# A change to a kernel

A Trainium2 kernel in raw Bass. Each change is traced through the code before it is run; then its result is given, and at the end why.

## The inputs

From the reference program:

~~~python
kernel_name = 'mk_xattn_ffn_d2_seqx_r4_28ab5e'
~~~

The reference program's inputs, by name, type and shape:

~~~text
x: float32 [4, 512, 256]
ctx_1024: float32 [4, 512, 256]
L0_xattn_Wq: float32 [256, 256]
L0_xattn_bq: float32 [256]
L0_xattn_Wk: float32 [256, 256]
L0_xattn_bk: float32 [256]
L0_xattn_Wv: float32 [256, 256]
L0_xattn_bv: float32 [256]
L0_xattn_Er: float32 [512, 16]
L0_ffn_ln1_w: float32 [256]
L0_ffn_ln1_b: float32 [256]
L0_ffn_ln2_w: float32 [256]
L0_ffn_ln2_b: float32 [256]
L0_ffn_Wqkv: float32 [256, 768]
L0_ffn_bqkv: float32 [768]
L0_ffn_Wo: float32 [256, 256]
L0_ffn_bo: float32 [256]
L0_ffn_gate_W: float32 [256, 8]
L0_ffn_fc1_w: float32 [8, 1024, 256]
L0_ffn_fc1_b: float32 [8, 1024]
L0_ffn_fc2_w: float32 [8, 256, 1024]
L0_ffn_fc2_b: float32 [8, 256]
L1_xattn_Wq: float32 [256, 16, 64]
L1_xattn_bq: float32 [16, 64]
L1_xattn_Wk: float32 [256, 16, 64]
L1_xattn_bk: float32 [16, 64]
L1_xattn_Wv: float32 [256, 16, 64]
L1_xattn_bv: float32 [16, 64]
L1_xattn_Wo: float32 [16, 64, 256]
L1_xattn_bo: float32 [256]
L1_ffn_router_w: float32 [16, 256]
L1_ffn_router_b: float32 [16]
L1_ffn_expert_w: float32 [16, 256, 256]
~~~

## The kernel

This version passes the check below. Parts that the changes do not touch are left out, as marked.

~~~python
from contextlib import ExitStack
import concourse.bass as bass
from concourse import mybir
ALU = mybir.AluOpType
ACT = mybir.ActivationFunctionType
AX = mybir.AxisListType
F32 = mybir.dt.float32
F32R = mybir.dt.float32r
BF16 = mybir.dt.bfloat16
I32 = mybir.dt.int32
P = 128
D = 256
DK = D // P
B, S = 4, 512
T = B * S
TB = T // P
RT = S // P
# ... lines 18 to 24 left out
HP = H1 // 2
# ... lines 26 to 55 left out
for _n in range(B + 3):
    T_USES += [("t", _n, _k) for _k in range(DK) if _n < B]
    T_USES += [("w", 2 * (_n - 1) + _i) for _i in range(2) if 0 <= _n - 1 < B]
    T_USES += [("i",)] * (_n == 1)
    T_USES += [("n", _n - 2, _k) for _k in range(DK) if 0 <= _n - 2 < B]
    T_USES += [("g", _n - 3)] * (_n >= 3)
T_USES += [("g", B - 1)] * (("g", B - 1) not in T_USES)
T_AT = {use: i for i, use in enumerate(T_USES)}
NTB = 4
MIX_FIRST = [0, 1, 2, 3, 4, 5, 6, 8, 9, 10, 11, 7, 12, 13, 14, 15]
def sums_order(order):
    sums = [(order[0], 0)]
    for before, tb in zip(order, order[1:]):
        sums += [(tb, 0), (before, 1)]
    return sums + [(order[-1], 1)]
SUMS0 = sums_order(MIX_FIRST)
def head_of(g, j):
    return g // 2 * 2 * HQ + 2 * j + g % 2
def columns_of(g):
    return slice(g // 2 * P, g // 2 * P + P), slice(DH0 * (g % 2), DH0 * (g % 2) + DH0)
NUA = RT * HQ // 2
A_USES = [("l", 0), ("l", 1), ("q", 0), ("k", 0), ("q", 1)] + [("v", _t) for _t in range(RT)] + [("l", 2), ("l", 3)]
for _n in range(NJ + 1):
    A_USES += [("k", (_n + 1) // 2)] * (_n % 2 == 1 and _n + 1 < NJ)
    A_USES += [("h", _n // 2 - 3)] * (_n in (8, 12, 16))
    A_USES += [("q", (_n + 4) // 2)] * (_n % 2 == 0 and _n + 4 < NJ)
    A_USES += [("h", (_n - 7) // 2)] * (_n in (7, 11, 15))
    A_USES += [("v", _n + RT)] * (_n < TB - RT)
    A_USES += [("l", _i) for _i in range(4, TB // 2)] * (_n == 0)
    A_USES += [("p", _n - 1), ("o", _n - 1)] * (_n >= 1)
A_AT = {use: i for i, use in enumerate(A_USES)}
A_W = {use: i for i, use in enumerate([_u for _u in A_USES if _u[0] != "p"])}
A_GROUPS, A_UPTO, A_BY = [], [], {"act": 0, "dve": 0}
for _t in range(NJ * NUA):
    _r, _pr = divmod(_t % NUA, 2)
    for _js in ([(0, 1)] if _r < 2 else [(0,), (1,)]):
        _who = "act" if (_r, _pr) == (3, 0) else "dve"
        A_BY[_who] += 1
        A_GROUPS.append((_t, _js, _who, A_BY[_who]))
    A_UPTO.append(len(A_GROUPS))
A_DONE = {}
for _t, _js, _who, _k in A_GROUPS:
    A_DONE.setdefault((_t // 2), {})[_who] = _k
NC1 = B * HP
NST = NC1 * RT
VG, NV1 = 4, 6
def _v_chunks(s):
    m, r = divmod(s, RT)
    if m == 0:
        return [r] if r else []
    if s < NST and r == 2 and m % VG in (2, 3) and m // VG + 1 < NC1 // VG:
        return [RT * (m // VG + 1) + m % VG - 2]
# ... lines 108 to 123 stand in the diff
COLS = {}
_at = 0
for _name, _n in [("bq0", 2), ("bk0", 2), ("ln1w", 2), ("ln1b", 2), ("ln2w", 2), ("ln2b", 2), ("bqkv", 6),
                  ("bq1", HP), ("bk1", HP)]:
    COLS[_name] = _at
    _at += _n
NCOLS = _at
def build(nc, A, out):
    with ExitStack() as ctx:
        sem = lambda name: ctx.enter_context(nc.semaphore(name))
        base = nc.sbuf_base + 31 & ~31
        at = [base]
        def region(nbytes):
            o = at[0]
            at[0] += nbytes + 31 & ~31
            assert at[0] <= nc.sbuf_usable_end, at[0]
            return o
        def place(name, shape, dt, o=None):
            n = 1
            for s in shape[1:]:
                n *= s
            nbytes = n * (2 if dt == BF16 else 4)
            return nc.alloc_sbuf_tensor_at(name, shape, dt, offset=region(nbytes) if o is None else o)
        KB = 1024
        X = place("X", [P, TB, D], F32)
        rQB = region(32 * KB)
        rKT = region(16 * KB)
        rR1 = region(32 * KB)
        NT = place("NT", [P, DK, T], F32)
        rVE = region(TB * H0 * VW0 * 4)
        rPT = region(28 * KB)
        rPb = region(8 * KB)
        rW0 = region(6 * KB)
        rWF = region(8 * KB)
        rQS = region(8 * KB)
        rnrm = region(4 * KB)
        nrm = place("nrm", [P, 4, D], F32, rnrm)
        VE = place("VE", [P, TB, H0, VW0], F32, rVE)
        Hs = place("Hs", [P, TB, D], F32, rKT)
        ON = place("ON", [P, TB, D], F32, rR1 + 16 * KB)
        EN = [place(f"EN{r}", [P, HQ, P * r + P], F32, rQB + KB * r * (r + 1)) for r in range(RT)]
        OSa = [place(f"OSa{i}", [P, S], F32, rQB + 20 * KB + 2 * KB * i) for i in range(2)]
        QPa = [place(f"QPa{i}", [P, S], F32, rQB + 24 * KB + 2 * KB * i) for i in range(3)]
        CTA = place("CTA", [P, DK, T], F32, rKT)
        SR = [place(f"SR{r}", [P, HQ, P * r + P], F32, rR1 + KB * r * (r + 1)) for r in range(RT)]
        SN = [place(f"SN{i}", [P, S], F32, rR1 + 20 * KB + 2 * KB * i) for i in range(6)]
        PTa = [[place(f"PTa{i}_{r}", [P, HQ, P * r + P], F32, rPT + 20 * KB * i + KB * r * (r + 1)) for r in range(RT)]
               for i in range(2)]
# ... lines 172 to 236 left out
        O1T = [place("O1T0", [P, HP, S], F32, rPT), place("O1T1", [P, HP, S], F32, rVE)]
# ... lines 238 to 274 left out
        PS = [PD[i // 2][:, i % 2, :] for i in range(8)]
        SB, TRA = PS[2:5], PS[5:7]
        TR1, OUT1, GB = PS[4:6], PS[6], PS[7]
        STB, MB = PS[4:7], PS[7]
        HQ8 = P // HQ
        xs = nc.dram_tensor("tokens_normalised", (T, D), F32, kind="Internal").ap()
        ys = nc.dram_tensor("pair_outputs", (NT0 * P, D), F32, kind="Internal").ap()
        rel = [[nc.dram_tensor(f"rel{i}_{r}", (P, HQ * (P * r + P)), F32, kind="Internal").ap() for r in range(RT)]
# ... lines 283 to 334 left out
        c_pv = sem("c_pv")
        c_ot = sem("c_out_copied")
# ... lines 337 to 384 left out
        def _(sp):
# ... lines 386 to 490 left out
            sp.wait_ge(c_gr, G_AT["v", NC1 // VG * RT - 1] + 1)
            for k in range(DK):
                sp.dma_start(WE0[:, :, k], mixture_weights(0, 2, k)).then_inc(ld["we0"], 16)
            sp.wait_ge(c_pv, NC1 - 1)
            for k in range(DK):
                sp.dma_start(WE[:, 2:E1 // 2, k], mixture_weights(2, E1 // 2, k)).then_inc(ld["we1"], 16)
            sp.wait_ge(c_pv, NC1)
# ... lines 498 to 505 left out
        def _(pool):
# ... lines 507 to 576 left out
            for x in range(2):
                pool.wait_ge(s_hi, B + x)
                pool.wait_ge(c_gr, G_AT["n", 2 * (B - 1) + x] + 1)
# ... lines 580 to 583 left out
        def _(pe):
# ... lines 585 to 604 left out
            def rel_scores_a(n, r):
# ... lines 606 to 608 left out
                elif q >= 2:
# ... lines 610 to 798 left out
            def other_f(use):
# ... lines 800 to 803 left out
                elif use[0] == "h":
# ... lines 805 to 975 left out
            def bank1(use):
                if G_AT[use]:
                    pe.wait_ge(c_gr, G_AT[use])
                return GB
            def keys_c(m):
                b, p = divmod(m, HP)
                if m == 0:
                    pe.wait_ge(ld["wk1"], 16)
                    pe.wait_ge(ld["ctx1_0"], 16)
                if m == HP:
                    pe.wait_ge(ld["ctx1"], 16)
                project(bank1(("k", m)), lambda k: W1[:, 1, k, p * P:p * P + P], lambda k: CT1[:, k, b * S:b * S + S], S)\
                    .then_inc(c_gw, 1)
            def queries_c(m):
                b, p = divmod(m, HP)
                if m == 0:
                    pe.wait_ge(ld["wq1"], 16)
                project(bank1(("q", m)), lambda k: W1[:, 0, k, p * P:p * P + P], lambda k: NT[:, k, b * S:b * S + S], S)\
                    .then_inc(c_gw, 1)
            def values_to_bank(i):
                g, c = divmod(i, RT)
                b, p = divmod(g * VG, HP)
                if i == 0:
                    pe.wait_ge(ld["wv1"], 16)
                if b == 1 and p == 0:
                    pe.wait_ge(ld["ctx1"], 16)
                project(bank1(("v", i)), lambda k: CT1[:, k, b * S + c * P:b * S + c * P + P],
                        lambda k: W1[:, 2, k, p * P:p * P + VG * P], VG * P).then_inc(c_gw, 1)
            def project_out(i):
                b, q = divmod(i, RT)
                pe.wait_ge(c_ot, HP * (b + 1))
                if i == 0:
                    pe.wait_ge(ld["wo1"], 16)
                bank = bank1(("o", i))
                for p in range(HP):
                    last = mm(bank[:, 0:D], O1T[b % 2][:, p, q * P:q * P + P], WO1[:, p, :], start=(p == 0),
                              stop=(p == HP - 1))
                last.then_inc(c_gw, 1)
            def scores_c(s):
                m, r = divmod(s, RT)
                if r == 0:
                    pe.wait_ge(c_gr, G_AT["q", m] + 1)
                if s >= 2:
                    pe.wait_ge(c_ex, s - 1)
                for j in range(2):
                    o = DH1 * j
                    last = mm(PD[s % 2][:, j, :], Q1[m % 2][o:o + DH1, r * P:r * P + P], K1[m % 2][o:o + DH1, :],
                              start=True, stop=True)
                last.then_inc(c_nat, 1)
            def transposes_c(s):
                pe.wait_ge(c_nm, s + 1)
                for j in range(2):
                    if s:
                        pe.wait_ge(c_ptd if j else c_pta, s)
                    for c in range(RT):
                        last = nc.tensor.transpose(TR1[j][:, c * P:c * P + P], P1[s % 4][:, j, c * P:c * P + P], idf[:])
                    last.then_inc(c_tr, 1)
            def values_c(i):
                m, c = divmod(i, RT)
                if c == 0:
                    pe.wait_ge(c_pta, RT * m + RT)
                    pe.wait_ge(c_ptd, RT * m + RT)
                    if m:
                        pe.wait_ge(c_ot, m)
                chunk = m // VG * RT + c
                if m % VG == 0:
                    pe.wait_ge(c_gr, G_AT["v", chunk] + 1)
                for j in range(2):
                    o = DH1 * j
                    last = mm(OUT1[o:o + DH1, :], V1[chunk % NV1][:, m % VG, o:o + DH1], PT1[m % 2][:, j, c, :], start=(c == 0),
                              stop=(c == RT - 1), skip_group_check=True)
                if c == RT - 1:
                    last.then_inc(c_pv, 1)
            def tokens_c(t, use, i):
                bank1((use, i))
                pe.wait_ge(ln_sem[t]["nrm"], 2 * i + 2)
                for k in range(DK):
                    for x in range(2):
                        last = nc.tensor.transpose(GB[:, (2 * k + x) * P:(2 * k + x + 1) * P],
                                                   nrm[:, (2 * i + x) % 4, k * P:k * P + P], idf[:])
                last.then_inc(c_gw, 1)
            def logits_d(b):
                bank1(("g", b))
                for q in range(RT):
                    tb = b * RT + q
                    for k in range(DK):
                        last = mm(GB[:, q * E1:q * E1 + E1], NT[:, k, tb * P:tb * P + P], RW[:, k, :], start=(k == 0),
                                  stop=(k == DK - 1), skip_group_check=True)
                last.then_inc(c_gw, 1)
            def experts_d(i, tb):
                b, q = divmod(tb, RT)
                t = slice(q * P, q * P + P)
                parts = [(NThi[b], WEhi), (NThi[b], WElo), (NTlo[b], WEhi)]
                for n, (x, w) in enumerate(parts):
                    for k in range(DK):
                        last = mm(PS[tb % 8][:].rearrange("p (e n) -> p e n", e=2), x[:, k, t], w[i][:, :, k, :], start=(n + k == 0),
                                  stop=(n + k == len(parts) + DK - 2))
                last.then_inc(s_y1, 1)
            def first_turn(tb):
                pe.wait_ge(s_ws, 1)
                pe.wait_ge(s_lo, tb // RT + 1 if tb < 14 else B + 1)
                if tb < 4:
                    pe.wait_ge(c_ex, NST - 1 if tb < 2 else NST)
                elif tb < 6:
                    pe.wait_ge(c_ptd if tb == 5 else c_pta, NST)
                elif tb == 6:
                    pe.wait_ge(c_ot, NC1)
                elif tb == 7:
                    pe.wait_ge(c_gr, N_G)
                else:
                    pe.wait_ge(s_m1, SUMS0.index((tb - 8, 1)) + 1)
                experts_d(0, tb)
            keys_c(0)
            values_to_bank(0)
# ... lines 1090 to 1119 stand in the diff
                    first_turn(1)
                if s == NST + 5:
                    first_turn(2)
                if s == AT_OUT[0]:
                    first_turn(3)
                if s == AT_OUT[1]:
                    first_turn(4)
                if s == AT_OUT[2]:
                    first_turn(5)
                if s == AT_OUT[3]:
                    first_turn(6)
                    first_turn(8)
                if s == AT_OUT[4]:
                    first_turn(9)
                if s == AT_OUT[5]:
                    first_turn(10)
                    first_turn(11)
            first_turn(7)
            for tb in range(12, TB):
                first_turn(tb)
            def turn(eq, i):
                pe.wait_ge(s_ws, eq * 2 + i + 1)
                for tb in range(TB):
                    if tb >= 8:
                        read = (2 * eq + i) * (2 * TB) + SUMS.index((tb - 8, 1)) + 1
                    elif isinstance(eq, int):
                        read = SUMS0.index((tb + 8, 1)) + 1
                    else:
                        read = (2 * eq + i - 1) * (2 * TB) + SUMS.index((tb + 8, 1)) + 1
                    pe.wait_ge(s_m1, read)
                    experts_d(i, tb)
            turn(0, 1)
            with pe.Fori(1, E1 // 4) as eq:
                for i in range(2):
                    turn(eq, i)
        @block.scalar
        def _(act):
            af = nc.scalar.activation
            act.wait_ge(s_eps, 2)
            def sqrt_a(i, tb0, tb1):
                act.wait_ge(ln_sem[0]["var"], i + 1)
                af(sd[:, tb0:tb1], mv[:, tb0:tb1, 1], ACT.Sqrt, bias=eps_c[:, 0:1]).then_inc(ln_sem[0]["sd"], 1)
            def tokens_a(i):
                act.wait_ge(a_mw, A_W["l", i] + 1)
                af(NT[:, :, 2 * i * P:2 * (i + 1) * P], MB[:].rearrange("p (k t) -> p k t", k=DK), ACT.Copy).then_inc(a_mr, 1)
            def rel_copy_first(n, r):
                q, w = n * RT + r, P * r + P
                act.wait_ge(a_e, q + 1)
                to = PTa[1][r] if n else EN[r]
                af(to[:, 0:2, :], PD[2 * q % 3][:, :, 0:w], ACT.Copy).then_inc(a_en, 1)
            def queries_a(m):
                act.wait_ge(a_mw, A_W["q", m] + 1)
                af(QPa[m % 3][:], MB[:], ACT.Identity, scale=DH0 ** -0.5, bias=bq0s[:, m % 2:m % 2 + 1])\
                    .then_inc(a_mr, 1)
            def keys_a(m):
                act.wait_ge(a_mw, A_W["k", m] + 1)
                for e in range(2):
                    last = af(Ka[(2 * m + e) % 3][:], MB[:], ACT.Identity, scale=hmask[:, e:e + 1],
                              bias=bpad[:, e, 2 + m % 2:3 + m % 2])
                last.then_inc(a_mr, 1)
            def rel_copy(n, u):
# ... lines 1181 to 1186 left out
                af(EN[r][:, h:h + 2, :], PD[0][:, :, 0:P * r + P], ACT.Copy).then_inc(a_en, 1)
            def exp_a(n, u):
                w, ku = P * (u // 2) + P, n * NSU + 2 * u
                for i in range(2):
                    act.wait_ge(a_tt, ku + i + 1)
                    sn = SN[(ku + i) % 6][:, 0:w]
                    af(sn, sn, ACT.Exp, bias=nm[:, (ku + i) % 16:(ku + i) % 16 + 1], scale=-1.0).then_inc(a_ex, 1)
            def weights_a(t):
                n, u = divmod(t, NUA)
                r, pr = divmod(u, 2)
                for i in range(A_UPTO[t - 1] if t else 0, A_UPTO[t]):
                    _, js, who, _ = A_GROUPS[i]
                    if who == "act":
# ... lines 1200 to 1205 left out
                        af(PTa[n % 2][r][:, j:j + len(js), :], TRA[i % 2][:, 0:len(js) * (r + 1) * P], ACT.Copy)\
                            .then_inc(a_pt[who], 1)
            def copy_out_a(n):
# ... lines 1209 to 1211 left out
                af(OSa[n % 2][:], MB[:], ACT.Copy).then_inc(a_mr, 1)
            def sqrt_h(b):
                act.wait_ge(ln_sem["h"]["var"], b + 1)
                t = slice(RT * b, RT * b + RT)
                af(sdh[:, 0, t], mv[:, t, 1], ACT.Sqrt, bias=eps_c[:, 0:1])
                af(sdh[:, 1, t], mv[:, t, 1], ACT.Sqrt, scale=1.0 + LN_EPS, bias=eps2_c[:, 0:1])\
                    .then_inc(ln_sem["h"]["sd"], 1)
            def tokens_h(i):
                for k in range(DK):
                    w, bcol = COLS["ln1w"] + k, COLS["ln1b"] + k
                    last = af(NT[:, k, 2 * i * P:2 * (i + 1) * P], MB[:, 2 * k * P:2 * (k + 1) * P], ACT.Identity,
# ... lines 1223 to 1227 left out
            def keys_h(bank, b, half):
                for e in range(2):
                    last = af(KP[:, 2 * half + e, b * S:b * S + S], bank[:], ACT.Identity, scale=hmask[:, e:e + 1],
                              bias=bpad[:, e, 14 + half:15 + half])
                return last
            def queries_h(bank, m):
                half = m % 2
                for e in range(2):
                    last = af(QP[(2 * m + e) % 4][:], bank[:], ACT.Identity, scale=hmask[:, e:e + 1],
# ... lines 1237 to 1295 left out
            def exp_f(s):
# ... lines 1297 to 1301 left out
                for x in range(2):
                    af(PTf[n % 2][c][:, 2 * pr + x, :], STB[(2 * s + x) % 3][:, 0:S - c * P], ACT.Exp, scale=DH0 ** -0.5)\
                        .then_inc(f_ex, 1)
            def copy_out(n):
# ... lines 1306 to 1308 left out
                af(OS[n % 2][:], MB[:], ACT.Copy).then_inc(f_mr, 1)
# ... lines 1310 to 1325 left out
            def attended_t(b, k):
                bank = t_written(act, ("t", b, k))
                af(NT[:, k, b * S:b * S + S], bank[:], ACT.Copy).then_inc(t_read(("t", b, k)), 1)
            def sqrt_t(b):
                act.wait_ge(ln_sem[2]["var"], b + 1)
                t = slice(RT * b, RT * b + RT)
                af(sd[:, t], mv[:, t, 1], ACT.Sqrt, bias=eps_c[:, 0:1]).then_inc(ln_sem[2]["sd"], 1)
            def normalised_t(b):
                bank = t_written(act, ("n", b, 0))
                w, bcol = COLS["ln2w"], COLS["ln2b"]
                af(NT[:, 0, b * S:b * S + S], bank[:], ACT.Identity, scale=cols[:, w:w + 1], bias=cols[:, bcol:bcol + 1])\
# ... lines 1337 to 1345 left out
            def tokens(j):
                act.wait_ge(s_e["xt"], j + 1)
                for k in range(DK):
                    w, bcol = COLS["ln2w"] + k, COLS["ln2b"] + k
                    last = af(xT[:, k, :], PS[0][:, k * P:k * P + P], ACT.Identity, scale=cols[:, w:w + 1],
                              bias=cols[:, bcol:bcol + 1])
                last.then_inc(s_e["xT"], 1)
            def moe0_tile(j, s, last=False):
# ... lines 1354 to 1358 left out
                for f in range(FK):
                    if f % 4 == 0:
                        act.wait_ge(s_e["f"], 2 * j + 1 + f // 4)
                    ins = af(hT[s][:, f, :], PS[1 + 2 * s + f // 4][:, f % 4 * P:f % 4 * P + P], ACT.Gelu,
# ... lines 1363 to 1369 left out
                    moe0_tile(2 * jp + s, s)
            moe0_tile(NT0 - 3, 0)
            moe0_tile(NT0 - 2, 1)
            moe0_tile(NT0 - 1, 0, last=True)
            act.wait_ge(s_rt["in0"], 1)
            af(lg2[:, :, 0:E0], lg2[:, :, 0:E0], ACT.Exp).then_inc(s_rt["exp0"], 1)
            def keys_c(m):
                act.wait_ge(c_gw, G_AT["k", m] + 1)
                c = COLS["bk1"] + m % HP
                af(K1[m % 2][:], GB[:], ACT.Identity, bias=cols[:, c:c + 1]).then_inc(c_gr, 1)
            def exp_c(s):
                act.wait_ge(c_max, s + 1)
                if s >= 4:
                    act.wait_ge(c_tr, 2 * s - 6)
                    act.wait_ge(c_rc, s - 3)
                for j in range(2):
                    last = af(P1[s % 4][:, j, :], PD[s % 2][:, j, :], ACT.Exp, bias=nm1[:, s % 4, j:j + 1],
                              accum_out=sm1[:, s % 4, j:j + 1])
                last.then_inc(c_ex, 1)
            def weights_c(s):
                m, r = divmod(s, RT)
                act.wait_ge(c_tr, 2 * s + 1)
                if r == 0 and m >= 2:
                    act.wait_ge(c_pv, m - 1)
                af(PT1[m % 2][:, 0, :, r * P:r * P + P], TR1[0][:].rearrange("p (c q) -> p c q", c=RT), ACT.Copy)\
                    .then_inc(c_pta, 1)
            def sqrt_c(t, b):
                act.wait_ge(ln_sem[t]["var"], b + 1)
                tb = slice(RT * b, RT * b + RT)
                af(sd[:, tb], mv[:, tb, 1], ACT.Sqrt, bias=eps_c[:, 0:1]).then_inc(ln_sem[t]["sd"], 1)
            def tokens_c(i):
                act.wait_ge(c_gw, G_AT["m", i] + 1)
                af(NT[:, :, 2 * i * P:2 * (i + 1) * P], GB[:].rearrange("p (k t) -> p k t", k=DK), ACT.Copy).then_inc(c_gr, 1)
            def tokens_d(i):
                act.wait_ge(c_gw, G_AT["n", i] + 1)
                bank = GB[:].rearrange("p (k t) -> p k t", k=DK)
                if i >= 2 * (B - 1):
                    x = i % 2
                    af(NThi[B - 1][:, :, 2 * P * x:2 * P * (x + 1)], bank, ACT.Copy).then_inc(s_hi, 1)
                af(NT[:, :, 2 * i * P:2 * (i + 1) * P], bank, ACT.Copy).then_inc(c_gr, 1)
            def high_part(b):
                act.wait_ge(c_gw, G_AT["q", NC1 - 1] + 1)
                act.wait_ge(c_gr, G_AT["n", 2 * b + 1] + 1)
                af(NThi[b][:], NT[:, :, b * S:b * S + S], ACT.Copy).then_inc(s_hi, 1)
            def router_exp(i, t0, t1):
                act.wait_ge(s_rt["in1"], i + 1)
                af(lg2[:, t0:t1, 0:E1], lg2[:, t0:t1, 0:E1], ACT.Exp).then_inc(s_rt["exp1"], 1)
            keys_c(0)
# ... lines 1418 to 1446 stand in the diff
        @block.vector
        def _(dve):
            v = nc.vector
            done = [0]
            def link(ins):
                done[0] += 1
                ins.then_inc(chain, 1)
                dve.wait_ge(chain, done[0])
            v.memset(VE[:, :, :, DH0:VW0], 1.0).then_inc(s_init, 1)
            v.memset(lg[:], LOW).then_inc(s_init, 1)
            def stats_a(tb0, tb1):
                for tb in range(tb0, tb1):
                    last = v.bn_stats(st[:, tb, :], X[:, tb])
                link(last)
                for tb in range(tb0, tb1):
                    last = v.bn_aggr(mv[:, tb, :], st[:, tb, :])
                last.then_inc(ln_sem[0]["var"], 1)
            def rstd_a(i, tb0, tb1):
                dve.wait_ge(ln_sem[0]["sd"], i + 1)
                link(v.reciprocal(rstd[:, tb0:tb1], sd[:, tb0:tb1]))
            def normalise_a(i):
                if i >= 2:
                    dve.wait_ge(a_mw, A_W["l", i - 2] + 1)
                for tb in (2 * i, 2 * i + 1):
                    v.tensor_scalar(nrm[:, tb % 4], X[:, tb], mv[:, tb, 0:1], rstd[:, tb:tb + 1], ALU.subtract, ALU.mult)\
                        .then_inc(ln_sem[0]["nrm"], 1)
            def rel_copy_first(n, r):
                q, w = n * RT + r, P * r + P
                dve.wait_ge(a_e, q + 1)
                to = PTa[1][r] if n else EN[r]
                v.tensor_copy(to[:, 2:4, :], PD[(2 * q + 1) % 3][:, :, 0:w]).then_inc(a_end, 1)
            dve.wait_ge(ld["x0"], 16)
            dve.wait_ge(s_init, 2)
            stats_a(0, RT)
            dve.wait_ge(ld["const"], 32)
            link(v.tensor_reduce(hmask[:], idf[:].rearrange("p (j e d) -> p e j d", e=2, j=HQ), AX.XY, ALU.add))
            v.tensor_scalar(bq0s[:], cols[:, COLS["bq0"]:COLS["bq0"] + 2], DH0 ** -0.5, None, ALU.mult).then_inc(s_bp, 1)
            for e in range(2):
                last = v.tensor_scalar(bpad[:, e, :], cols[:, 0:16], hmask[:, e:e + 1], None, ALU.mult)
            link(last)
            for e in range(2):
                v.tensor_scalar(bpad[:, e, 14:16], bpad[:, e, 14:16], hmask[:, e:e + 1], -1.0, ALU.add, ALU.add)                    .then_inc(s_bp, 1)
            rstd_a(0, 0, RT)
            normalise_a(0)
            normalise_a(1)
            dve.wait_ge(ld["x1"], 16)
            stats_a(RT, TB)
            for r in range(RT):
# ... lines 1495 to 1823 left out
            def normalise_c0(i):
# ... lines 1825 to 1828 left out
                if b:
                    dve.wait_ge(c_gw, G_AT["m", i - 2] + 1)
# ... lines 1831 to 1833 left out
            def queries_c(m):
                dve.wait_ge(c_gw, G_AT["q", m] + 1)
                c = COLS["bq1"] + m % HP
                v.tensor_scalar(Q1[m % 2][:], GB[:], cols[:, c:c + 1], DH1 ** -0.5, ALU.add, ALU.mult).then_inc(c_gr, 1)
            def values_c(i):
                dve.wait_ge(c_gw, G_AT["v", i] + 1)
                p = i // RT * VG % HP
                v.tensor_tensor(V1[i % NV1][:], GB[:].rearrange("p (g d) -> p g d", g=VG),
                                rows1[:, p * P:p * P + VG * P].rearrange("p (g d) -> p g d", g=VG), ALU.add).then_inc(c_gr, 1)
            def negmax_c(s):
                dve.wait_ge(c_nat, s + 1)
                if s >= 4:
                    dve.wait_ge(c_ex, s - 3)
                v.tensor_reduce(nm1[:, s % 4, :], PD[s % 2][:], AX.X, ALU.max, negate=True).then_inc(c_max, 1)
            def recip_c(s):
                dve.wait_ge(c_ex, s + 1)
                v.reciprocal(rc1[:, s % 4, :], sm1[:, s % 4, :]).then_inc(c_rc, 1)
            def normalise_c(s):
                dve.wait_ge(c_rc, s + 1)
                for j in range(2):
                    last = v.tensor_scalar(P1[s % 4][:, j, :], P1[s % 4][:, j, :], rc1[:, s % 4, j:j + 1], None, ALU.mult)
                last.then_inc(c_nm, 1)
            def weights_c(s):
                m, r = divmod(s, RT)
                dve.wait_ge(c_tr, 2 * s + 2)
                if r == 0 and m >= 2:
                    dve.wait_ge(c_pv, m - 1)
                v.tensor_copy(PT1[m % 2][:, 1, :, r * P:r * P + P], TR1[1][:].rearrange("p (c q) -> p c q", c=RT))\
                    .then_inc(c_ptd, 1)
            def add_out(i):
                dve.wait_ge(s_xb, i + 1)
                dve.wait_ge(c_gw, G_AT["o", i] + 1)
                v.tensor_tensor(X[:, i], GB[:, 0:D], X[:, i], ALU.add).then_inc(c_gr, 1)
            def stats_d(tb):
                dve.wait_ge(c_gr, G_AT["o", tb] + 1)
# ... lines 1869 to 1874 left out
            def normalise_d(i):
                b, x = divmod(i, 2)
                if x == 0:
                    dve.wait_ge(ln_sem[4]["sd"], b + 1)
                    link(v.reciprocal(rstd[:, RT * b:RT * b + RT], sd[:, RT * b:RT * b + RT]))
                if b:
                    dve.wait_ge(c_gw, G_AT["n", i - 2] + 1)
                for tb in (2 * i, 2 * i + 1):
                    v.tensor_scalar(nrm[:, tb % 4], X[:, tb], mv[:, tb, 0:1], rstd[:, tb:tb + 1], ALU.subtract, ALU.mult)\
                        .then_inc(ln_sem[4]["nrm"], 1)
            def logits_d(b):
                dve.wait_ge(c_gw, G_AT["g", b] + 1)
                v.tensor_tensor(lg[:, RT * b:RT * b + RT, 0:E1], GB[:, 0:RT * E1].rearrange("p (t e) -> p t e", e=E1),
                                rb_row[:].unsqueeze(1).to_broadcast([P, RT, E1]), ALU.add).then_inc(c_gr, 1)
            def gates_d(i, t0, t1):
                t, n = slice(t0, t1), t1 - t0
                dve.wait_ge(c_gr, G_AT["g", t1 // RT - 1] + 1)
                link(v.tensor_reduce(gA[:, t], lg[:, t, 0:E1], AX.X, ALU.max))
                v.tensor_tensor(lg2[:, t, 0:E1], lg[:, t, 0:E1], over(gA[:, t], E1, n), ALU.subtract)\
                    .then_inc(s_rt["in1"], 1)
                dve.wait_ge(s_rt["exp1"], i + 1)
                link(v.tensor_reduce(gA[:, t], lg2[:, t, 0:E1], AX.X, ALU.add))
                link(v.reciprocal(gB[:, t], gA[:, t]))
                link(v.tensor_tensor(lg[:, t, 0:E1], lg2[:, t, 0:E1], over(gB[:, t], E1, n), ALU.mult))
                top_mask(E1, TOP1, t0, t1)
                link(v.tensor_tensor(gat[:, t], gat[:, t], lg[:, t, 0:E1], ALU.mult))
                link(v.tensor_reduce(gA[:, t], gat[:, t], AX.X, ALU.add))
                link(v.tensor_scalar(gA[:, t], gA[:, t], EPS, None, ALU.add))
                link(v.reciprocal(gB[:, t], gA[:, t]))
                link(v.tensor_tensor(gat[:, t], gat[:, t], over(gB[:, t], E1, n), ALU.mult))
                link(v.tensor_reduce(gC[:, t], gat[:, t], AX.X, ALU.add))
                link(v.tensor_scalar(gA[:, t], gC[:, t], EPS, None, ALU.max))
                link(v.reciprocal(gB[:, t], gA[:, t]))
                link(v.tensor_tensor(gat[:, t], gat[:, t], over(gB[:, t], E1, n), ALU.mult))
                link(v.tensor_scalar(gC[:, t], gC[:, t], EPS, None, ALU.mult))
                for tb in range(t0, t1):
                    v.tensor_scalar(X[:, tb], X[:, tb], gC[:, tb:tb + 1], None, ALU.add).then_inc(s_gc, 1)
            gat_flat = gat[:].rearrange("p t e -> p (t e)")
            def split_weights(pair, i):
                if isinstance(pair, int) and pair == 0:
                    w = WE0[:]
                else:
                    w = WE[:, bass.ds(2 * pair, 2), :, :]
                v.tensor_scalar(WEhi[i][:], w, 1.0, None, ALU.mult).then_inc(s_wh, 1)
                dve.wait_ge(s_wh, pair + 1)
                v.scalar_tensor_tensor(WElo[i][:], w, 1.0, WEhi[i][:].bitcast(F32), ALU.mult, ALU.subtract)\
                    .then_inc(s_ws, 1)
            def sums_0(tb, o):
                if o == 0:
                    dve.wait_ge(s_y1, MIX_FIRST.index(tb) + 1)
                    dve.wait_ge(s_gc, tb + 1)
                else:
                    dve.wait_ge(s_m1, SUMS0.index((tb, 0)) + 1)
                v.scalar_tensor_tensor(X[:, tb], PS[tb % 8][:, o * D:o * D + D], gat[:, tb, o:o + 1], X[:, tb],
                                       ALU.mult, ALU.add).then_inc(s_m1, 1)
            dve.wait_ge(ld["rows1"], 32)
            values_c(0)
            for tb in range(RT):
                combine(tb)
# ... lines 1934 to 1959 stand in the diff
                    normalise_c0(s // 8 * 2 + s % 8 - 1)
# ... lines 1961 to 1968 stand in the diff
                    split_weights(0, 0)
                if s == NST + 2:
                    gates_d(0, 0, 12)
                if s == AT_OUT[0] + 2:
                    sums_0(0, 0)
                    sums_0(1, 0)
                    sums_0(0, 1)
                if s == AT_OUT[1] + 2:
                    sums_0(2, 0)
                    sums_0(1, 1)
                    sums_0(3, 0)
                    sums_0(2, 1)
                if s == AT_OUT[2] + 2:
                    sums_0(4, 0)
                    sums_0(3, 1)
                if s == AT_OUT[3] + 2:
                    sums_0(5, 0)
                    sums_0(4, 1)
                if s == AT_OUT[4] + 2:
                    dve.wait_ge(ld["we1"], 16 * DK)
                    split_weights(1, 1)
                    sums_0(6, 0)
                    sums_0(5, 1)
                    sums_0(8, 0)
                    sums_0(6, 1)
                if s == AT_OUT[5] + 2:
                    sums_0(9, 0)
                    sums_0(8, 1)
                    sums_0(10, 0)
                    sums_0(9, 1)
                    sums_0(11, 0)
                    sums_0(10, 1)
            gates_d(1, 12, TB)
            sums_0(7, 0)
            sums_0(11, 1)
            sums_0(12, 0)
            sums_0(7, 1)
            sums_0(13, 0)
            sums_0(12, 1)
            sums_0(14, 0)
            sums_0(13, 1)
            sums_0(15, 0)
            sums_0(14, 1)
            sums_0(15, 1)
            def turn(eq, i, last=False):
                for tb, o in SUMS:
                    if o == 0:
                        dve.wait_ge(s_y1, (2 * eq + i) * TB + tb + 1)
# ... lines 2017 to 2031 left out
def kernel(**inputs):
# ... lines 2033 to 2038 left out
    packed = np.concatenate([
        col(x["L0_xattn_bq"], 2), col(x["L0_xattn_bk"], 2), col(x["L0_ffn_ln1_w"], 2), col(x["L0_ffn_ln1_b"], 2),
        col(x["L0_ffn_ln2_w"], 2), col(x["L0_ffn_ln2_b"], 2), col(x["L0_ffn_bqkv"], 6),
        col(x["L1_xattn_bq"], HP), col(x["L1_xattn_bk"], HP)], axis=1)
# ... lines 2043 to 2070 left out
    for name, a in arrays.items():
        a = np.ascontiguousarray(a)
        given[f"in_{name}"] = a
        A[name] = nc.dram_tensor(f"in_{name}", a.shape, mybir.dt.from_np(a.dtype), kind="ExternalInput").ap()
    out = nc.dram_tensor("out_0", (T, D), F32, kind="ExternalOutput").ap()
# ... lines 2076 to 2078 left out
~~~

## The check

Each version is built for the chip and then run in the instruction-level simulator with its race detector on. The run must end, and the outputs must be finite and agree with the reference within bounds. A version can fail by a data race, a semaphore race, a deadlock, NaN or inf, wrong values, a read of memory that it has not written, or a refusal by the build. The simulator fills memory that was never written with NaN and refuses most reads of bytes that still belong to an earlier tile.

## Change 1, to the kernel above

~~~diff
--- before.py
+++ after.py
@@ -108,16 +108,15 @@
     if s < NST and r >= 2 and m % VG == 0:
         return [RT * (m // VG) + r]
     return []
-C_USES = [("k", 0), ("v", 0), ("m", 0), ("m", 1), ("q", 0)]
-for _s in range(NST + 40):
-    _m, _r = divmod(_s, RT)
-    _b, _w = divmod(_m - HP - 1, HP)
-    C_USES += [("kq"[_r:_r + 1], _m + 1)] * (_r < 2 and _m + 1 < NC1)
-    C_USES += [("v", _i) for _i in _v_chunks(_s)]
-    C_USES += [("m", _m)] * (_r == 3 and 2 <= _m < 2 * B)
-    C_USES += [("o", _b * RT + _w)] * (_r == 3 and 0 <= _b < B and _w < RT)
-    C_USES += [("n", 2 * _b + _w - 4)] * (_r == 3 and 0 <= _b < B and _w in (4, 5))
-    C_USES += [("g", _b)] * (_r == 3 and 0 <= _b < B and _w == 6)
+def _uses_c(s):
+    m, r = divmod(s, RT)
+    b, w = divmod(m - HP - 1, HP)
+    uses = [("kq"[r:r + 1], m + 1)] * (r < 2 and m + 1 < NC1) + [("v", i) for i in _v_chunks(s)]
+    uses += [("m", m)] * (r == 3 and 2 <= m < 2 * B) + [("o", b * RT + w)] * (r == 3 and 0 <= b < B and w < RT)
+    return uses + [("n", 2 * b + w - 4)] * (r == 3 and 0 <= b < B and w in (4, 5)) + [("g", b)] * (r == 3 and 0 <= b < B and w == 6)
+C_STEP = [_uses_c(_s) for _s in range(NST + 40)]
+C_PAIR = [C_STEP[_s] + C_STEP[_s + 1] for _s in range(0, NST, 2)]
+C_USES = [("k", 0), ("v", 0), ("m", 0), ("m", 1), ("q", 0)] + [_use for _uses in C_STEP for _use in _uses]
 G_AT = {_use: _i for _i, _use in enumerate(C_USES)}
 N_G = len(C_USES)
 AT_OUT = [NST + RT + 7 + RT * _w for _w in range(7)]
@@ -1090,30 +1089,46 @@
             for i in range(2):
                 tokens_c(3, "m", i)
             queries_c(0)
-            for s in range(NST + 40):
-                m, r = divmod(s, RT)
-                if s < NST:
-                    scores_c(s)
-                if 2 <= s < NST + 2:
+            def to_bank(use):
+                kind, i = use
+                if kind == "k":
+                    keys_c(i)
+                elif kind == "q":
+                    queries_c(i)
+                elif kind == "v":
+                    values_to_bank(i)
+                elif kind == "m":
+                    tokens_c(3, "m", i)
+                elif kind == "o":
+                    project_out(i)
+                elif kind == "n":
+                    tokens_c(4, "n", i)
+                else:
+                    logits_d(i)
+            for s in range(0, NST, 2):
+                uses = C_PAIR[s // 2]
+                scores_c(s)
+                scores_c(s + 1)
+                if s >= 2 and not uses:
                     transposes_c(s - 2)
-                if 6 <= s < NST + 6:
+                if s >= 6:
                     values_c(s - 6)
-                if r == 0 and ("k", m + 1) in G_AT:
-                    keys_c(m + 1)
-                if r == 1 and ("q", m + 1) in G_AT:
-                    queries_c(m + 1)
-                for i in _v_chunks(s):
-                    values_to_bank(i)
-                if r == 3 and 2 <= m < 2 * B:
-                    tokens_c(3, "m", m)
-                if r == 3:
-                    b, w = divmod(m - HP - 1, HP)
-                    if ("o", b * RT + w) in G_AT and w < RT:
-                        project_out(b * RT + w)
-                    if 0 <= b < B and w in (4, 5):
-                        tokens_c(4, "n", 2 * b + w - 4)
-                    if 0 <= b < B and w == 6:
-                        logits_d(b)
+                    values_c(s - 5)
+                if s >= 2 and uses:
+                    transposes_c(s - 2)
+                for use in uses[:1]:
+                    to_bank(use)
+                if s >= 2:
+                    transposes_c(s - 1)
+                for use in uses[1:]:
+                    to_bank(use)
+            for s in range(NST, NST + 40):
+                if s < NST + 2:
+                    transposes_c(s - 2)
+                if s < NST + 6:
+                    values_c(s - 6)
+                for use in C_STEP[s]:
+                    to_bank(use)
                 if s == NST:
                     first_turn(0)
                 if s == NST + 1:
@@ -1418,29 +1433,52 @@
             sqrt_c(3, 0)
             for i in range(2):
                 tokens_c(i)
-            for s in range(NST + 40):
+            def outputs_c(m):
+                b, p = divmod(m, HP)
+                act.wait_ge(c_pv, m + 1)
+                af(O1T[b % 2][:, p, :], OUT1[:], ACT.Copy).then_inc(c_ot, 1)
+            def from_bank(use):
+                kind, i = use
+                if kind == "k":
+                    keys_c(i)
+                elif kind == "m":
+                    tokens_c(i)
+                elif kind == "n":
+                    tokens_d(i)
+            for s in range(0, NST, 2):
+                uses = C_PAIR[s // 2]
                 m, r = divmod(s, RT)
-                if s < NST:
-                    exp_c(s)
-                if 2 <= s < NST + 2:
+                if r == 2 and m >= 2:
+                    outputs_c(m - 2)
+                exp_c(s)
+                exp_c(s + 1)
+                if s >= 2:
                     weights_c(s - 2)
-                if r == 0 and ("k", m + 1) in G_AT:
-                    keys_c(m + 1)
-                if r == 1 and 2 <= m < NC1 + 2:
-                    b, p = divmod(m - 2, HP)
-                    act.wait_ge(c_pv, m - 1)
-                    af(O1T[b % 2][:, p, :], OUT1[:], ACT.Copy).then_inc(c_ot, 1)
+                for use in uses[:1]:
+                    from_bank(use)
+                if s >= 2:
+                    weights_c(s - 1)
+                for use in uses[1:]:
+                    from_bank(use)
                 if s in (8, 16, 24):
                     sqrt_c(3, s // 8)
-                if r == 3 and 2 <= m < 2 * B:
-                    tokens_c(m)
+                b, w = divmod(m - HP - 1, HP)
+                if r == 0 and 0 <= b < B and w == 4:
+                    sqrt_c(4, b)
+                if m == NC1 - 1:
+                    for i in range(2 * (r // 2), min(2 * (r // 2) + 2, B - 1)):
+                        high_part(i)
+            for s in range(NST, NST + 40):
+                m, r = divmod(s, RT)
+                if s < NST + 2:
+                    weights_c(s - 2)
+                if r == 1 and m < NC1 + 2:
+                    outputs_c(m - 2)
+                for use in C_STEP[s]:
+                    from_bank(use)
                 b, w = divmod(m - HP - 1, HP)
                 if r == 1 and 0 <= b < B and w == 4:
                     sqrt_c(4, b)
-                if r == 3 and 0 <= b < B and w in (4, 5):
-                    tokens_d(2 * b + w - 4)
-                if m == NC1 - 1 and r < B - 1:
-                    high_part(r)
                 if s == NST + 3:
                     router_exp(0, 0, 12)
             router_exp(1, 12, TB)
@@ -1934,26 +1972,45 @@
             for i in range(2):
                 normalise_c0(i)
             queries_c(0)
+            def from_bank(use):
+                kind, i = use
+                if kind == "q":
+                    queries_c(i)
+                elif kind == "v":
+                    values_c(i)
+                elif kind == "o":
+                    add_out(i)
+                elif kind == "g":
+                    logits_d(i)
+            def normalise_of(s):
+                m, r = divmod(s, RT)
+                b, w = divmod(m - HP - 2, HP)
+                if (r, w) in ((2, 3), (0, 4)) and 0 <= b < B:
+                    normalise_d(2 * b + w - 3)
             for s in range(NST + 40):
                 m, r = divmod(s, RT)
-                if s < NST:
+                if s < NST and s % 2 == 0:
+                    uses = C_PAIR[s // 2]
                     negmax_c(s)
-                if 1 <= s < NST + 1:
-                    recip_c(s - 1)
-                if 1 <= s < NST + 1:
-                    normalise_c(s - 1)
-                if 2 <= s < NST + 2:
+                    negmax_c(s + 1)
+                    normalise_of(s)
+                    recip_c(s)
+                    normalise_c(s)
+                    if s >= 2:
+                        weights_c(s - 2)
+                    recip_c(s + 1)
+                    normalise_c(s + 1)
+                    for use in uses[:1]:
+                        from_bank(use)
+                    if s >= 2:
+                        weights_c(s - 1)
+                    for use in uses[1:]:
+                        from_bank(use)
+                if NST <= s < NST + 2:
                     weights_c(s - 2)
-                if r == 1 and ("q", m + 1) in G_AT:
-                    queries_c(m + 1)
-                for i in _v_chunks(s):
-                    values_c(i)
-                if r == 3:
-                    b, w = divmod(m - HP - 1, HP)
-                    if ("o", b * RT + w) in G_AT and w < RT:
-                        add_out(b * RT + w)
-                    if 0 <= b < B and w == 6:
-                        logits_d(b)
+                if s >= NST:
+                    for use in C_STEP[s]:
+                        from_bank(use)
                 if 1 <= m < 2 * B - 1 and m % 2:
                     combine(RT * ((m + 1) // 2) + r)
                 if s in (9, 10, 17, 18, 25, 26):
@@ -1961,8 +2018,8 @@
                 b, w = divmod(m - HP - 2, HP)
                 if r == 0 and 0 <= b < B and w < RT:
                     stats_d(b * RT + w)
-                if (r, w) in ((2, 3), (0, 4)) and 0 <= b < B:
-                    normalise_d(2 * b + w - 3)
+                if s >= NST:
+                    normalise_of(s)
                 if s == NST - 6:
                     dve.wait_ge(ld["we0"], 16 * DK)
                     dve.wait_ge(c_ot, HP * (B - 1) + 1)
~~~

### Trace

1. Diff, in order.
 - Use list: `_uses_c(s)`, `C_STEP`, `C_PAIR` and a rebuilt `C_USES`. These set `G_AT`, `N_G` and the order of uses of bank GB.
 - PE: `to_bank`, and a loop in pairs of steps: two `scores_c`, two `values_c`, `transposes_c` around the first use, then a tail from `NST`. Banks PD, TR1, OUT1, GB; semaphores c_nat, c_tr, c_pv, c_gw.
 - ACT: `outputs_c` made a helper, called at r==2 before the exps; two `exp_c`, `weights_c`, uses; `sqrt_c(4,b)` at r==0; `high_part` in groups.
 - DVE: `from_bank`, `normalise_of`; two `negmax_c`, then recips, normalises, weights, uses; the tail is as before but for the recip and normalise of 127, now in pair 126.

2. Use list. Old order per step is k/q, v chunks, m, o, n, g. `_uses_c` returns the same order under the same conditions. `"kq"[r:r+1]` is "k" at r=0 and "q" at r=1. The five opening uses remain, so G_AT("q",0)=4 and G_AT("k",1)=5. Both PE loops and both reader loops walk this list. Each `bank1` waits for all earlier reads, so c_gr stays serial although ACT and DVE both increment it. `w == 6`, with VG=4, and NV1, NC1//VG in use fit HP=8: NC1=32, NST=128. `C_STEP[s]` exists up to NST+39.

3. First pairs. Does `scores_c(1)`, now ahead of `keys_c(1)`, lose a wait that protected PD[1]? `scores_c(0)` waits c_gr >= 4+1; `bank1(("k",1))` waits c_gr >= 5. The values are equal, so nothing is lost for the bank. Pair 0: PE scores 0,1, k1, q1, v1. ACT exp 0,1, k1. DVE negmax 0,1, recip and normalise 0,1, q1, v1. Pair 2: `scores_c(2)` wants c_ex>=1 and `scores_c(3)` wants c_ex>=2, both supplied by pair 0. T(0) wants c_nm>=1, then v2; T(1) wants c_pta and c_ptd >=1, then v3. ACT W(0) and DVE W(0) precede those, and DVE W(0) needs only T(0). No cycle.

4. General pair s, slots. `exp_c(s+1)` waits c_tr >= 2s-4, that is T(s-3), issued in pair s-2, and c_rc >= s-2, recip(s-3), also in pair s-2. `negmax_c(s+1)` waits c_ex >= s-2 for nm1. P1, nm1 and sm1 have four slots and s-4, s-3 are retired. `transposes_c(s-1)` waits c_nm >= s (pair s-2) and c_pta/c_ptd >= s-1, the weights of s-2, which both readers issue before their W(s-1). If the first use belongs to DVE, DVE reaches it after recip(s+1), which needs exp(s+1); ACT issues that before W(s-2). This closes.

5. Do the paired values deadlock on OUT1? For i=4m, s=4m+6: c_pta and c_ptd >= 4m+4 = s-2 come from pair s-2. c_ot >= m comes from `outputs_c(m-1)`, the first thing ACT does in this same pair (r=2). That waits c_pv >= m, from i=4m-1 in pair 4m+4. The move before the exps is what supplies it. PT1: W(4m) runs in pair 4m+2 and waits c_pv >= m-1, from i=4m-5 in pair 4m. Closed.

6. V1 reuse, six slots. Chunk 4g+2 replaces 4g-4, last read by i=16g-4; chunk 4g+3 replaces 4g-3, last read by i=16g-3. In pair s=16g+2 PE issues V(16g-4) and V(16g-3) before any use. The Trainium skill's TensorE page states that matmuls complete in program order, so c_gw for the chunk implies those reads ended. Both uses follow both values, so no slot is overwritten early. First reads of chunks 2,3 fall in pair 16g+8, after their c_gr. K1/Q1: k(m+1) and q(m+1) go out in pair 4m after scores(4m), so readers of m-1 are past.

7. Normalisation for "n". b=2: stats_d(11) at s=116 waits c_gr of o11, a use of pair 114. ACT `sqrt_c(4,2)` sits at the end of pair 116 and waits var; DVE reaches stats after its block, needing nothing later from ACT. normalise_d(4) is in pair 118, before recip, with sd ready. PE n4 in pair 118 waits nrm >= 10, which it gives. Had it stayed after the DVE uses, PE would block ahead of T(117), on which DVE W(117) waits; the move avoids that. normalise_d(5) at s=120 serves n5 in pair 122. The slot wait `c_gw` of n(i-2) is kept.

8. "m" uses. m2 is in pair 10 and needs nrm >= 6; normalise_c0(2) runs at s=9, waiting on `sqrt_c(3,1)` in ACT pair 8, whose var comes from combine at s=7. m3 is in pair 14, normalise_c0(3) at s=10. m6 is in pair 26, normalise_c0(6) at s=25. Each producer sits in an earlier trip.

9. Outputs and project_out. o(8/2·b+w) with w=0: m=8b+9, pair r=2, waits c_ot >= 8b+8, met by `outputs_c(8b+7)` at the head of ACT's same pair. Pair loop gives outputs 0..29, the tail at s=129 and 133 gives 30 and 31. None is missing or doubled. V(124) at s=130 waits c_ot >= 31: ACT gives it at s=129 after V(123), also s=129.

10. Hand-over at 128. Pair 126 holds recip and normalise 126,127 and T(124),T(125); the tail has T(126),T(127) and V(122)..V(127), W(126),W(127). Use g2 (s=127) is in pair 126, after n5. `high_part` gives 0,1 in pair 124 and 2 in pair 126, all three with their waits kept. `split_weights(0,0)` at 122 follows a superset of the old DVE work. `first_turn(0)` needs c_ex >= 127, s_ws and s_lo, all produced without it.

11. The placement of P1, WE0, NThi and the splits is in left-out lines. exp(3) now precedes W(0) on ACT, but its c_max chain runs through DVE and PE, and nothing printed shows a reader left behind.

12. Weighing: no wait is dropped, each wait traced above has its producer in an earlier trip or earlier in the same one, and every slot is retired. The riskiest access is the V1 overwrite of chunk 4g+3 with `values_c(s - 5)` pulled forward; `values_c(s - 5)` ahead of `to_bank` closes it. The likely result is a clean run.

Verdict before the run: it passes the check (chance of passing: 88 in 100).

### Result

The version passed the check. It also gave the right result on a Trainium2 chip.

## Why change 1 passed

A near version deadlocked:

~~~text
DeadlockException: Deadlock detected!
simulate(): machine quiescent with 22 timeline(s) still parked — deadlock:
  core 0 I-12320: parked on SemWait { wait: SyncWait { sync_type: semaphore, id: 189, ant_name: Some("c_bank_written"), wait_mode: sem_ge_imm, wait_value: Some(59), wait_reg: None }, receive_overhead_ns: 8 }
  core 0 I-1551: parked on SemWait { wait: SyncWait { sync_type: semaphore, id: 249, ant_name: Some("moe1_tokens_high"), wait_mode: sem_ge_imm, wait_value: Some(1), wait_reg: None }, receive_overhead_ns: 35 }
[cut]
~~~

From that version to this one:

~~~diff
--- before.py
+++ after.py
@@ -1983,4 +1983,9 @@
                 elif kind == "g":
                     logits_d(i)
+            def normalise_of(s):
+                m, r = divmod(s, RT)
+                b, w = divmod(m - HP - 2, HP)
+                if (r, w) in ((2, 3), (0, 4)) and 0 <= b < B:
+                    normalise_d(2 * b + w - 3)
             for s in range(NST + 40):
                 m, r = divmod(s, RT)
@@ -1989,4 +1994,5 @@
                     negmax_c(s)
                     negmax_c(s + 1)
+                    normalise_of(s)
                     recip_c(s)
                     normalise_c(s)
@@ -2013,6 +2019,6 @@
                 if r == 0 and 0 <= b < B and w < RT:
                     stats_d(b * RT + w)
-                if (r, w) in ((2, 3), (0, 4)) and 0 <= b < B:
-                    normalise_d(2 * b + w - 3)
+                if s >= NST:
+                    normalise_of(s)
                 if s == NST - 6:
                     dve.wait_ge(ld["we0"], 16 * DK)
~~~

The weak point is bank use `("n", 0)`. With HP = 8 it falls at s = 55, is the first use of pair 54, and has G_AT 58 (5 opening uses, 28 k/q, 15 v, 6 m and 4 o come before it). PE issues it between `transposes_c(52)` and `transposes_c(53)`. `tokens_c(4, "n", 0)` waits for two increments from `normalise_d(0)`, and DVE's `weights_c(53)` waits c_tr >= 108, which comes from `transposes_c(53)`.

In the near version `normalise_d(0)` came at the end of DVE's trip 54, behind `weights_c(53)`. DVE therefore waited for PE's transpose, PE was stuck in front of it at the n use, and that use waited for DVE. The message agrees. The parked wait `c_bank_written` >= 59 equals G_AT 58 + 1, most likely ACT's `tokens_d(0)`. The `moe1_tokens_high` wait is likely downstream.

This version calls `normalise_of(s)` straight after the two `negmax_c`, ahead of `weights_c(s - 1)`, so the rows exist when PE reaches the use. `stats_d(3)` in trip 52 precedes it, and its `sqrt_c(4, 0)` is in ACT's pair 52.

The rule comes from the code's in-order waits and the message: a producer must not stand behind a wait that its own consumer's queue satisfies only behind the use.

The trace in hindsight. The forecast was right, and step 7 decided it. It traced n4 in pair 118 and said that with the later placement PE would block ahead of T(117), which DVE's W(117) needs. The near run shows the same cycle at the first n use, n0 in pair 54.

Step 4 is false in "recip(s-3), also in pair s-2": recip(s-3) is issued in pair s-4, so the wait is met even earlier.

Step 12 named the V1 overwrite as the riskiest access; the near run points to the place in step 7 instead. Step 6's recount of V1 holds.

Step 11 rested on left-out lines for P1, WE0, NThi and the splits. The simulator pass found no fault there, and the separate chip run gave the right result.

To carry over. When steps are paired and a bank use moves between two transposes, check that whatever feeds that use is issued on its own engine ahead of any wait for the transpose behind the use.
